# A change to a kernel

A Trainium2 kernel in raw Bass. Each change is traced through the code before it is run; then its result is given, and at the end why.

## The inputs

From the reference program:

~~~python
kernel_name = 'mk_gnn_preln_d2_gnn_r8_077df8'
~~~

The reference program's inputs, by name, type and shape:

~~~text
x: float32 [6250, 256]
src: int32 [206250]
dst: int32 [206250]
edge_attr_10: float32 [206250, 10]
edge_attr_4: float32 [206250, 4]
edge_weight: float32 [206250]
L0_gnn_w1: float32 [256, 256]
L0_gnn_gamma1: float32 [256]
L0_gnn_beta1: float32 [256]
L0_gnn_w2: float32 [256, 256]
L0_gnn_eps_weight: float32 [1]
L0_gnn_gamma_h: float32 [256]
L0_gnn_beta_h: float32 [256]
L1_gnn_w_00_0: float32 [64, 64]
L1_gnn_w_11_0: float32 [64, 64]
L1_gnn_w_01_1: float32 [64, 64]
L1_gnn_w_10_1: float32 [64, 64]
L1_gnn_fc_w1: float32 [10, 64]
L1_gnn_fc_w2: float32 [64, 1]
~~~

## The kernel

This version passes the check below. Parts that the changes do not touch are left out, as marked.

~~~python
import concourse.bass as bass
from concourse import mybir
from concourse.alu_op_type import AluOpType as ALU
from contextlib import ExitStack
N, E, D, MUL = 6250, 206250, 256, 64
P = 128
J = 4
# ... lines 8 to 13 stand in the diff
NPAD = PAIRS * 2 * P
FAR = 8192
CH = 400
NCH = NPAD // CH
LAST = N - (NCH - 1) * CH
TILE_ROOM = 6 * 2 * D
EMB, HID = 10, 64
KROUND = 256
# ... lines 22 to 24 left out
DST_TILES = -(-SB // P)
f32, i32, bf16 = mybir.dt.float32, mybir.dt.int32, mybir.dt.bfloat16
ACT = mybir.ActivationFunctionType
AX = mybir.AxisListType
FEATURES = [MUL + 3 * i for i in range(MUL)] + list(range(MUL)) + [MUL + 3 * i + v for v in (1, 2) for i in range(MUL)]
# ... lines 30 to 33 left out
class Memory:
    def __init__(self, nc, ctx):
        def sb(name, shape, dt=f32):
            return ctx.enter_context(nc.sbuf_tensor(name, shape, dt))
# ... lines 38 to 43 left out
        at = [3 * NPAD]
# ... lines 45 to 48 left out
        self.w_edge = part((SB + 1) * J)
        self.attr = part(SB * J * 4).rearrange("p (t j c) -> p t j c", j=J, c=4)
        self.w1T = part(2 * D).rearrange("p (k o) -> p k o", k=2)
        self.w2T = part(2 * D).rearrange("p (k o) -> p k o", k=2)
        self.emb = part(SLOTS * P).rearrange("p (u e) -> p u e", u=SLOTS)
        self.hid = part(2 * 2 * P).rearrange("p (b q e) -> p b q e", b=2, q=2)
        self.fc1 = part(4 * HID)
# ... lines 56 to 58 left out
        self.rows = sb("rows", [P, SLOTS, J, D])
        self.idx = sb("idx", [P, SLOTS, J], i32)
# ... lines 61 to 64 left out
        self.rel = sb("rel", [P, SB + 1, J])
        self.coef = sb("coef", [P, SB + 1, J, 4])
        self.sel = sb("sel", [P, 2, J, 4, W])
        self.stage = self.coef[:, 0:2 * 5 * 2 * P // (4 * J), :, :].rearrange("p (b x) j c -> p b (x j c)", b=2)\
# ... lines 69 to 74 left out
        self.dst_f, self.dst_z = tiles[:, 0], tiles[:, 1]
# ... lines 76 to 83 left out
        self.rounds_i = sb("rounds_i", [1, 1], i32)
        self.iota0 = sb("iota0", [P, W])
        self.iota = sb("iota", [P, W])
        self.wk = sb("wk", [P, 5, D])
        self.fc2 = sb("fc2", [P, 2])
# ... lines 89 to 91 left out
        self.bn_par = sb("bn_par", [P, 4, 2])
        self.eps_w = sb("eps_w", [P, 1])
# ... lines 94 to 110 left out
        self.ps = [ctx.enter_context(nc.psum_tensor(f"bank{i}", [P, 512], f32)) for i in range(8)]
# ... lines 112 to 117 left out
def sems(nc, ctx, *names):
    return [ctx.enter_context(nc.semaphore(n)) for n in names]
def pair_rows(table, i):
    return table[bass.ds(i * (2 * P), 2 * P), :].rearrange("(a p) f -> p a f", p=P)
def at(i, *steps):
    return isinstance(i, int) and i in steps
def node_pairs(eng, step, peeled=2, unroll=2):
    assert PAIRS % unroll == 1 and peeled % unroll == 0
    for i in range(peeled):
        step(i, i % unroll, i // unroll, i < 2)
    with eng.Fori(peeled // unroll, PAIRS // unroll) as s:
        for b in range(unroll):
            step(unroll * s + b, b, s, False)
    step(PAIRS - 1, 0, PAIRS // unroll, False)
def variance(nc, m, dve, chain, var_ready, mark, i, b, src):
    nc.vector.bn_stats(m.st6[:, b, 0, :], src[:, 0, :])
    nc.vector.bn_stats(m.st6[:, b, 1, :], src[:, 1, :]).then_inc(chain, 1)
    dve.wait_ge(chain, 2 * i + 1)
    dve.sem_inc(mark, 1)
    nc.vector.bn_aggr(m.tmv[:, b, 0, :], m.st6[:, b, 0, :])
    nc.vector.bn_aggr(m.tmv[:, b, 1, :], m.st6[:, b, 1, :]).then_inc(var_ready, 1)
def norm_factors(nc, m, dve, chain, std_ready, ready, i, b, factors_read):
    if factors_read is not None:
        dve.wait_ge(factors_read, i - 1)
    dve.wait_ge(std_ready, i + 1)
    nc.vector.reciprocal(m.rstd[:, b, :], m.std[:, b, :]).then_inc(chain, 1)
    dve.wait_ge(chain, 2 * i + 2)
    nc.vector.scalar_tensor_tensor(m.nmr[:, b, :], m.tmv[:, b, :, 0], -1.0, m.rstd[:, b, :],
                                   ALU.mult, ALU.mult).then_inc(ready, 1)
# ... lines 147 to 163 stand in the diff
        hT_bank = [m.ps[b] for b in range(2)]
        g_bank = [m.ps[2 + b] for b in range(2)]
        gT_bank = [m.ps[4 + b] for b in range(2)]
        spans, bases = m.ps[6], m.ps[7]
        x_t, h_t, xh_t, g_t = m.x_in, m.tile_a[:, 2:4], m.tile_b[:, 0:2], m.tile_b[:, 2:4]
        half = PAIRS // 2
        alpha = (2.0 * MUL) ** -0.5
        @block.sync
        def _(sp):
            def store_g(i, b):
                sp.wait_ge(g_sb, i + 1)
                sp.sem_inc(mark_s, 1)
                sp.dma_start(pair_rows(m.g_tab, i), g_t[:, b]).then_inc(g_out[b], 16)
            def store_xh(i, b):
# ... lines 178 to 192 stand in the diff
                store_g(i, i % 2)
            for sem in (xh_out, g_out):
                sp.wait_ge(sem[0], 16 * (half + 1))
                sp.wait_ge(sem[1], 16 * half)
        @block.vector
        def _(dve):
            steps = [0]
            def link(ins):
                steps[0] += 1
                ins.then_inc(tail, 1)
                dve.wait_ge(tail, steps[0])
# ... lines 204 to 208 left out
            def step(i, u, s, first):
                b = u % 2
                dve.wait_ge(x_in[u], 16 * s + 16)
                variance(nc, m, dve, chain, var_ready, mark_d, i, b, x_t[u])
                norm_factors(nc, m, dve, chain, std_ready, factors, i, b, None if first else h_ready)
                if not at(i, 0):
                    hT_out(i - 1, 1 - b, first or at(i, 2))
                aside(i)
            def aside(i):
                for k in range(DST_TILES):
                    if at(i, k + 1):
                        dve.wait_ge(dst_in[k], 16)
                        link(nc.vector.tensor_copy(m.dst_f[:, k, :], m.dst_f[:, k, :].bitcast(i32)))
                    if at(i, k + 2):
                        link(nc.vector.scalar_tensor_tensor(m.dst_z[:, k, :], m.dst_f[:, k, :], float(FAR),
                                                            m.dst_f[:, k, :], ALU.is_lt, ALU.mult))
                        nc.vector.tensor_reduce(m.colmin[:, k:k + 1], m.dst_f[:, k, :], AX.X, ALU.min)
                    if at(i, k + 3):
                        link(nc.vector.tensor_reduce(m.colspan[:, k:k + 1], m.dst_z[:, k, :], AX.X, ALU.max))
                if at(i, DST_TILES + 3):
                    dve.wait_ge(constants, 3)
                    link(nc.vector.tensor_tensor(m.colspan[:, :], m.colspan[:, :], m.colmin[:, :], ALU.subtract))
                    for k in range(DST_TILES):
                        for diag, col in ((m.diag_span, m.colspan), (m.diag_min, m.colmin)):
                            last = nc.vector.tensor_scalar(diag[:, P * k:P * (k + 1)], m.ident[:, :], col[:, k:k + 1],
                                                           None, ALU.mult)
                    last.then_inc(col_ready, 1)
                if at(i, DST_TILES + 4):
                    dve.wait_ge(small_in, 16 * 5)
                    nc.vector.tensor_scalar_mul(m.fc2[:, :], m.fc2[:, :], SILU_NORM / HID ** 0.5 / NEIGHBOURS ** 0.5)
                    link(nc.vector.tensor_scalar_mul(m.wk[:, :, :], m.wk[:, :, :], alpha))
                    for k, part, column, name in WK_BLOCKS:
                        if name == "w_11_0":
                            block_of_k = m.wk[MUL * part:MUL * (part + 1), k, MUL * column:MUL * (column + 1)]
                            nc.vector.tensor_scalar_mul(block_of_k, block_of_k, 3.0 ** -0.5)
                if at(i, DST_TILES + 5):
                    dve.wait_ge(spread, 1)
                    dve.wait_ge(constants, 5)
                    link(nc.vector.tensor_scalar_min(m.base_bc[:, :], bases[:, 0:DST_TILES * P], float(NPAD - W)))
                    link(nc.vector.tensor_reduce(m.spanmax[:, :], spans[:, 0:DST_TILES * P], AX.X, ALU.max))
                if at(i, DST_TILES + 6):
# ... lines 250 to 256 stand in the diff
                    link(nc.vector.tensor_tensor(m.rel[:, 0:SB, :], m.rel[:, 0:SB, :],
                                                 m.base_bc[:, 0:SB].unsqueeze(2).to_broadcast([P, SB, J]), ALU.subtract))
                    nc.vector.tensor_scalar_add(m.rel[:, SB, :], m.rel[:, 0, :], -float(W))
            node_pairs(dve, step, peeled=12, unroll=4)
# ... lines 261 to 278 stand in the diff
                    act.wait_ge(gT_ready, i - 1)
                    act.wait_ge(g_out[b], 16 * stored)
                nc.scalar.activation(g_t[:, b], g_bank[b][:, :].rearrange("p (a f) -> p a f", a=2), ACT.Copy).then_inc(g_sb, 1)
            def first_addend(i, b):
                act.wait_ge(gT_ready, i + 1)
                act.sem_inc(mark_a, 1)
                nc.scalar.activation(m.agg3[:, 0:2, bass.ds(i * (2 * P), 2 * P)],
                                     gT_bank[b][:, :].rearrange("p (k n) -> p k n", k=2), ACT.Copy,
                                     scale=m.eps_w[:, 0:1]).then_inc(addend, 1)
            def step(i, u, s, first):
                b = u % 2
                root(nc, m, act, var_ready, std_ready, i, b)
                act.wait_ge(factors, i + 1)
                if not first:
                    act.wait_ge(hT_ready, i - 1)
                    act.wait_ge(xh_ready, i - 1)
                for a in range(2):
                    last = nc.scalar.activation(h_t[:, b, a, :], x_t[u][:, a, :], ACT.Relu,
                                                bias=m.nmr[:, b, a:a + 1], scale=m.rstd[:, b, a:a + 1])
                last.then_inc(h_ready, 1)
                if not first:
                    g_evac(i - 2, b, 2 * s + u // 2 - 1, at(i, 2, 3))
                if not (first or at(i, 2)):
                    first_addend(i - 3, 1 - b)
            act.wait_ge(constants, 2)
            act.wait_ge(early_in, 32)
# ... lines 305 to 311 left out
        def _(pe):
            def transpose_h(i, b, first):
# ... lines 314 to 316 left out
                pe.sem_inc(mark_pe, 1)
                for a in range(2):
                    for k in range(2):
                        last = nc.tensor.transpose(hT_bank[b][:, 2 * P * k + P * a:2 * P * k + P * (a + 1)],
                                                   h_t[:, b, a, P * k:P * (k + 1)], m.ident[:, :])
                last.then_inc(hT_ready, 1)
            def multiply(i, b, first):
# ... lines 324 to 326 left out
                pe.sem_inc(mark_pe, 1)
                for a in range(2):
                    for k in range(2):
                        last = nc.tensor.matmul(g_bank[b][:, D * a:D * (a + 1)],
                                                m.hT[:, b, 2 * P * k + P * a:2 * P * k + P * (a + 1)],
                                                m.w1T[:, k, :], start=(k == 0), stop=(k == 1))
                last.then_inc(g_ready, 1)
            def transpose_g(i, b, first):
# ... lines 335 to 337 left out
                pe.sem_inc(mark_pe, 1)
                for a in range(2):
                    for k in range(2):
                        last = nc.tensor.transpose(gT_bank[b][:, 2 * P * k + P * a:2 * P * k + P * (a + 1)],
                                                   g_t[:, b, a, P * k:P * (k + 1)], m.ident[:, :])
                last.then_inc(gT_ready, 1)
            def step(i, u, s, first):
                b = u % 2
                transpose_h(i, b, first)
                if not at(i, 0):
                    multiply(i - 1, 1 - b, first or at(i, 2))
                if not first:
                    transpose_g(i - 2, b, at(i, 2, 3))
                if at(i, DST_TILES + 3):
                    pe.wait_ge(col_ready, 1)
                    nc.tensor.matmul(spans[:, 0:DST_TILES * P], m.ones[:, :], m.diag_span, start=True, stop=True)
                    nc.tensor.matmul(bases[:, 0:DST_TILES * P], m.ones[:, :], m.diag_min, start=True, stop=True).then_inc(spread, 1)
            pe.wait_ge(constants, 4)
            pe.wait_ge(early_in, 32)
            node_pairs(pe, step, peeled=8, unroll=4)
# ... lines 358 to 361 left out
        def _(pool):
            nc.gpsimd.memset(m.dst_f[:, DST_TILES - 1, :], 0.0).then_inc(constants, 1)
            nc.gpsimd.memset(m.eps_bn[:, :], EPS).then_inc(constants, 1)
            nc.gpsimd.memset(m.ident[:, :], 0.0).then_inc(made, 1)
            pool.wait_ge(made, 1)
            nc.gpsimd.affine_select(out=m.ident[:, :], in_=m.ident[:, :], compare_op=ALU.not_equal, fill=1.0,
                                    base=0, pattern=[[-1, P]], channel_multiplier=1).then_inc(constants, 1)
            nc.gpsimd.memset(m.ones[:, :], 1.0).then_inc(constants, 1)
            nc.gpsimd.iota(m.iota0[:, :], pattern=[[1, W]], base=0, channel_multiplier=0,
                           allow_small_or_imprecise_dtypes=True)
            nc.gpsimd.iota(m.thresh[:, :], pattern=[[W, KROUND]], base=W, channel_multiplier=0,
                           allow_small_or_imprecise_dtypes=True).then_inc(constants, 1)
            def step(i, u, s, first):
                b = u % 2
                pool.wait_ge(h_ready, i + 1)
                if not first:
                    pool.wait_ge(xh_out[b], 16 * (2 * s + u // 2))
                pool.sem_inc(mark_p, 1)
                nc.gpsimd.tensor_tensor(xh_t[:, b], x_t[u], h_t[:, b], ALU.add).then_inc(xh_ready, 1)
# ... lines 381 to 392 stand in the diff
    ctx = ExitStack()
    with ctx:
        names = ("idx_landed", "emb_landed", "rows_landed")
        idx_landed, emb_landed, rows_landed = (sems(nc, ctx, *(f"{tag}{n}{u}" for u in range(SLOTS))) for n in names)
        (sel_ready, sums_ready, sums_sb, sumsT_ready, added, hid_ready, hid_sb, rad_ready, rad_sb, chain, mask_ready,
         mark_d, mark_pe, mark_p, mark_s) = sems(nc, ctx, *(tag + n for n in (
             "sel_ready", "sums_ready", "sums_sb", "sumsT_ready", "added", "hid_ready", "hid_sb", "rad_ready",
             "rad_sb", "chain", "mask_ready", "mark_d", "mark_pe", "mark_p", "mark_s")))
        block = ctx.enter_context(nc.Block())
        width = W if first else 4 * W
        sums = [m.ps[b][0:width, 0:D] for b in range(2)]
        sumsT = [m.ps[2 + b][:, 0:3 * W] for b in range(2)]
        hidden = [m.ps[4 + b][:, 0:2 * P] for b in range(2)]
# ... lines 406 to 435 stand in the diff
                    pe.wait_ge(hid_sb, g + SLOTS - 1)
                    pe.sem_inc(mark_pe, 1)
                    for q in range(2):
# ... lines 439 to 445 stand in the diff
                for j in range(J):
                    sel = m.sel0[:, b, j, :] if first else m.sel[:, b, j, :, :].rearrange("p c n -> p (c n)")
                    last = nc.tensor.matmul(sums[b], sel, m.rows[:, u, j, :], start=(j == 0), stop=(j == J - 1))
                last.then_inc(sums_ready, 1)
                if first:
                    pe.wait_ge(hid_sb, g + SLOTS + 1)
                    pe.wait_ge(rad_sb, g + 1)
                    pe.sem_inc(mark_pe, 1)
                    for q in range(2):
                        last = nc.tensor.matmul(radial[b][:, 2 * q:2 * q + 2], m.hid[:, b, q, :], m.fc2[:, :],
                                                start=True, stop=True)
                    last.then_inc(rad_ready, 1)
                pe.wait_ge(added, g + 1)
                pe.sem_inc(mark_pe, 1)
                if first:
                    for j in range(J):
                        nc.tensor.matmul(sumsT[b][:, 2 * W:3 * W], m.ones_b[:, :], m.maskb[:, b, j, :],
                                         start=(j == 0), stop=(j == J - 1))
                pe.wait_ge(sums_sb, g + SLOTS + 1)
                pe.sem_inc(mark_pe, 1)
                if first:
                    for k in range(2):
                        last = nc.tensor.transpose(sumsT[b][:, W * k:W * (k + 1)], sums_out[b][:, P * k:P * (k + 1)],
                                                   m.ident[0:W, 0:W])
                else:
                    for q, (_, (col, _)) in enumerate(PARTS[:4]):
# ... lines 472 to 484 stand in the diff
                    nc.scalar.activation(m.hid[:, b, :, :], hidden[b].rearrange("p (q e) -> p q e", q=2), ACT.Silu,
                                         scale=EMB ** -0.5).then_inc(hid_sb, 1)
                act.wait_ge(sums_ready, g + 1)
                if not first:
                    nc.scalar.activation(sums_out[b][:, D:D + MUL], sums[b][:, MUL:2 * MUL], ACT.Copy)
                nc.scalar.activation(sums_out[b][:, 0:D], sums[b], ACT.Copy).then_inc(sums_sb, 1)
            superblocks(nc, act, m, step)
        @block.vector
        def _(dve):
            dve.sem_inc(added, 2)
            dve.sem_inc(rad_sb, 2)
            def select(t, b, step, masks):
                mask = m.maskb[:, b] if first else m.maskf[:, b]
                rel = m.rel[:, bass.ds(t, 1), :].rearrange("p t j -> p (t j)")
                nc.vector.tensor_tensor(mask, m.iota[:, :].unsqueeze(1).to_broadcast([P, J, W]),
                                        rel.unsqueeze(2).to_broadcast([P, J, W]), ALU.is_equal).then_inc(mask_ready, 1)
                dve.wait_ge(mask_ready, masks + 1)
                if first:
                    w = m.w_edge[:, bass.ds(t * J, J)]
                    nc.vector.tensor_tensor(m.sel0[:, b], mask, w.unsqueeze(2).to_broadcast([P, J, W]),
                                            ALU.mult).then_inc(sel_ready, 1)
                else:
                    c = m.coef[:, bass.ds(t, 1), :, :].rearrange("p t j c -> p (t j) c")
                    nc.vector.tensor_tensor(m.sel[:, b], mask.unsqueeze(2).to_broadcast([P, J, 4, W]),
                                            c.unsqueeze(3).to_broadcast([P, J, 4, W]), ALU.mult).then_inc(sel_ready, 1)
# ... lines 510 to 513 left out
            nc.vector.tensor_copy(m.base_i[:, :], m.base_bc[0:1, 0:SB]).then_inc(chain, 1)
            dve.wait_ge(chain, 1)
            select(0, 0, 0, 0)
            rounds = dve.value_load(m.rounds_i[0:1, 0:1], min_val=1, max_val=KROUND)
            with dve.Fori(0, rounds) as r:
                with dve.Fori(0, STEPS) as i:
                    for u in range(SLOTS):
# ... lines 521 to 523 left out
                        if first:
                            dve.wait_ge(rad_ready, g + 1)
                            dve.sem_inc(mark_d, 1)
                            nc.vector.tensor_tensor(m.coef[:, bass.ds(t, 1), :, :].rearrange("p t j c -> p (t j) c"),
                                                    m.attr[:, bass.ds(t, 1), :, :].rearrange("p t j c -> p (t j) c"),
                                                    radial[b].unsqueeze(2).to_broadcast([P, J, 4]), ALU.mult).then_inc(rad_sb, 1)
# ... lines 530 to 539 left out
                dve.wait_ge(sel_ready, (r + 1) * SB + 1)
                nc.vector.tensor_scalar_add(m.iota[:, :], m.iota[:, :], float(W))
                nc.vector.tensor_scalar(m.base_f[:, :], m.base_f[:, :], float(W), float(NPAD - W),
                                        ALU.add, ALU.min).then_inc(chain, 1)
                dve.wait_ge(chain, 2 * r + 2)
                nc.vector.tensor_copy(m.base_i[:, :], m.base_f[:, :]).then_inc(chain, 1)
                dve.wait_ge(chain, 2 * r + 3)
def batch_factors(nc, m, dve, chain, at0, var_ready, std_ready, gamma, beta):
    for k in range(2):
        last = nc.vector.bn_aggr(m.mv[:, k, :], m.stats[:, k, :, :].rearrange("p c s -> p (c s)"))
    last.then_inc(var_ready, 1)
    dve.wait_ge(std_ready, 1)
    nc.vector.reciprocal(m.scale[:, :], m.tmp2[:, :]).then_inc(chain, 1)
    dve.wait_ge(chain, at0 + 1)
    nc.vector.tensor_tensor(m.scale[:, :], m.scale[:, :], m.bn_par[:, gamma, :], ALU.mult).then_inc(chain, 1)
    dve.wait_ge(chain, at0 + 2)
    nc.vector.tensor_tensor(m.tmp2[:, :], m.mv[:, :, 0], m.scale[:, :], ALU.mult).then_inc(chain, 1)
    dve.wait_ge(chain, at0 + 3)
    return nc.vector.tensor_tensor(m.shift[:, :], m.bn_par[:, beta, :], m.tmp2[:, :], ALU.subtract)
def second_product(nc, m):
    ctx = ExitStack()
    with ctx:
        (relu_ready, mm_ready, out_sb, stats_done, chain, deg_moved, norm_early, norm_late, deg_floor, deg_root, deg_ready, scale_ready, var1, std1,
         var2, std2, mark_d, mark_pe) = sems(nc, ctx, *("p_" + n for n in (
# ... lines 564 to 578 left out
        def _(sp):
# ... lines 580 to 585 left out
            sp.dma_start(m.deg[:, 0:early], m.norm_row[:, 0:early].to_broadcast([P, early])).then_inc(norm_early, 16)
            sp.dma_start(m.deg[:, early:NPAD], m.norm_row[:, early:NPAD].to_broadcast([P, NPAD - early])).then_inc(norm_late, 16)
# ... lines 588 to 592 left out
        def _(pe):
            def step(c, b, first, real):
                pe.wait_ge(relu_ready, c + 1)
                if not first:
                    pe.wait_ge(out_sb, c - 1)
                pe.sem_inc(mark_pe, 1)
                for k in range(2):
                    for q in range(2):
                        last = nc.tensor.matmul(banks[b][k], m.w2T[:, q, P * k:P * (k + 1)],
                                                m.agg3[:, q, bass.ds(c * CH, CH)], start=(q == 0), stop=(q == 1))
                last.then_inc(mm_ready, 1)
            chunks(pe, step)
        @block.scalar
        def _(act):
# ... lines 607 to 611 left out
            def step(c, b, first, real):
                for k in range(2):
                    chunk = m.agg3[:, k, bass.ds(c * CH, CH)]
                    last = nc.scalar.activation(chunk, chunk, ACT.Relu, bias=m.shift[:, k:k + 1], scale=m.scale[:, k:k + 1])
                last.then_inc(relu_ready, 1)
# ... lines 617 to 620 left out
        def _(dve):
            def statistics(c, real):
                for k in range(2):
                    last = nc.vector.bn_stats(m.stats[:, k, bass.ds(c, 1), :].rearrange("p c s -> p (c s)"),
# ... lines 625 to 634 left out
            batch_factors(nc, m, dve, chain, 0, var1, std1, 0, 1).then_inc(scale_ready, 1)
            def step(c, b, first, real):
                if at(c, 0):
                    dve.wait_ge(norm_early, 16)
                if at(c, 1):
                    dve.wait_ge(norm_late, 16)
                dve.wait_ge(mm_ready, c + 1)
                for k in range(2):
                    last = nc.vector.tensor_tensor(m.agg3[:, k, bass.ds(c * CH, CH)], banks[b][k],
                                                   m.deg[:, bass.ds(c * CH, CH)], ALU.mult)
                last.then_inc(out_sb, 1)
                if not at(c, 0):
                    dve.wait_ge(out_sb, c)
                    dve.sem_inc(mark_d, 1)
                    statistics(c - 1, CH)
# ... lines 650 to 654 left out
def between(nc, m):
    ctx = ExitStack()
    with ctx:
        xh_in, x2_out, h2_out = (sems(nc, ctx, *(f"b_{n}{u}" for u in range(4))) for n in ("xh_in", "x2_out", "h2_out"))
        (relu_ready, turned, x2_ready, var_ready, std_ready, factors, h2_ready, chain, mark_pe, mark_a, mark_d, mark_s) = sems(nc, ctx, *("b_" + n for n in (
# ... lines 660 to 664 left out
        def _(sp):
            def store_x2(i, u):
                sp.wait_ge(x2_ready, i + 1)
                sp.sem_inc(mark_s, 1)
                sp.dma_start(pair_rows(m.x2_tab, i), x2[:, u]).then_inc(x2_out[u], 16)
            def store_h2(i, u):
                sp.wait_ge(h2_ready, i + 1)
                sp.sem_inc(mark_s, 1)
                sp.dma_start(pair_rows(m.h2_tab, i), h2[:, u]).then_inc(h2_out[u], 16)
            def step(i, u, s, first):
                if not at(i, *early):
                    sp.wait_ge(x2_ready, i - 3)
                sp.dma_start(xh[:, u], pair_rows(m.xh_tab, i)).then_inc(xh_in[u], 16)
                if not first:
                    store_x2(i - 2, (u - 2) % 4)
                if not at(i, *early):
                    store_h2(i - 4, u)
# ... lines 682 to 690 left out
        def _(act):
            def norm(i, u, stored):
                act.wait_ge(factors, i + 1)
                if stored is not None:
                    act.wait_ge(h2_out[u], 16 * stored)
                    act.sem_inc(mark_a, 1)
                for a in range(2):
                    last = nc.scalar.activation(h2[:, u, a, :], x2[:, u, a, :], ACT.Relu,
                                                bias=m.nmr[:, u % 2, a:a + 1], scale=m.rstd[:, u % 2, a:a + 1])
                last.then_inc(h2_ready, 1)
            def step(i, u, s, first):
                if not first:
                    act.wait_ge(turned, i - 1)
                    act.sem_inc(mark_a, 1)
                for k in range(2):
                    last = nc.scalar.activation(relu[:, u % 2, k, :], m.agg3[:, k, bass.ds(i * (2 * P), 2 * P)], ACT.Relu,
                                                bias=m.shift[:, k:k + 1], scale=m.scale[:, k:k + 1])
                last.then_inc(relu_ready, 1)
                if not first:
                    norm(i - 2, (u - 2) % 4, None if at(i, 2, 3, 4, 5) else s - (u < 2))
                if not at(i, 0):
                    root(nc, m, act, var_ready, std_ready, i - 1, 1 - u % 2)
# ... lines 713 to 717 left out
        def _(pe):
            def step(i, b, s, first):
                pe.wait_ge(relu_ready, i + 1)
                if not first:
                    pe.wait_ge(x2_ready, i - 1)
                pe.sem_inc(mark_pe, 1)
                for a in range(2):
                    for k in range(2):
                        last = nc.tensor.transpose(m.ps[b][:, D * a + P * k:D * a + P * (k + 1)],
                                                   relu[:, b, k, P * a:P * (a + 1)], m.ident[:, :])
                last.then_inc(turned, 1)
            node_pairs(pe, step)
        @block.vector
        def _(dve):
# ... lines 732 to 734 left out
            def step(i, u, s, first):
                b = u % 2
                if not at(i, *early):
                    dve.wait_ge(h2_ready, i - 3)
                    dve.wait_ge(x2_out[u], 16 * s)
                dve.wait_ge(xh_in[u], 16 * s + 16)
                dve.wait_ge(turned, i + 1)
                nc.vector.tensor_tensor(x2[:, u], m.ps[b][:, :].rearrange("p (a f) -> p a f", a=2), xh[:, u],
                                        ALU.add).then_inc(x2_ready, 1)
                if not at(i, 0):
                    factors_of(i - 1, 1 - b, at(i, 1, 2))
                dve.wait_ge(x2_ready, i + 1)
                dve.sem_inc(mark_d, 1)
                variance(nc, m, dve, chain, var_ready, mark_d, i, b, x2[:, u])
            node_pairs(dve, step, peeled=4, unroll=4)
# ... lines 750 to 758 left out
def output(nc, m, out):
    ctx = ExitStack()
    with ctx:
        x2_in = sems(nc, ctx, "o_x2_in0", "o_x2_in1")
        out_s = sems(nc, ctx, "o_out0", "o_out1")
        staged, mm_ready, y_ready, mark_a, mark_pe, mark_p = sems(
# ... lines 765 to 770 stand in the diff
                if not first:
                    sp.wait_ge(y_ready, i - 1)
                sp.dma_start(m.tile_a[:, b], pair_rows(m.x2_tab, i)).then_inc(x2_in[b], 16)
            node_pairs(sp, step)
        @block.scalar
        def _(act):
            def step(i, b, s, first):
                if not first:
                    act.wait_ge(mm_ready, i - 1)
                    act.sem_inc(mark_a, 1)
                nc.scalar.activation(stage[:, b], m.acc[:, :, bass.ds(i * (2 * P), 2 * P)], ACT.Copy).then_inc(staged, 1)
            node_pairs(act, step)
        @block.tensor
        def _(pe):
            def step(i, b, s, first):
                pe.wait_ge(staged, i + 1)
                if not first:
# ... lines 788 to 796 stand in the diff
        def _(dve):
            def step(i, b, s, first):
                dve.wait_ge(x2_in[b], 16 * s + 16)
                dve.wait_ge(mm_ready, i + 1)
                if not first:
                    dve.wait_ge(out_s[b], 16 * s)
                nc.vector.tensor_tensor(m.tile_b[:, b], m.tile_a[:, b], m.ps[b][:, :].rearrange("p (a f) -> p a f", a=2),
                                        ALU.add).then_inc(y_ready, 1)
            node_pairs(dve, step)
        @block.gpsimd
        def _(pool):
            half = PAIRS // 2
            rest = N - (PAIRS - 1) * 2 * P
            def step(i, b, s, first):
                pool.wait_ge(y_ready, i + 1)
                pool.sem_inc(mark_p, 1)
                if isinstance(i, int) and i == PAIRS - 1:
                    assert rest <= P
                    pool.dma_start(out[i * 2 * P:N, :], m.tile_b[0:rest, b, 0, :]).then_inc(out_s[b], 16)
                else:
                    pool.dma_start(pair_rows(out, i), m.tile_b[:, b]).then_inc(out_s[b], 16)
            node_pairs(pool, step)
            pool.wait_ge(out_s[0], 16 * (half + 1))
            pool.wait_ge(out_s[1], 16 * half)
def build(nc, x, idx_rows, dst_rows, emb_rows, out, **w):
# ... lines 822 to 828 stand in the diff
        sweep(nc, m, 2, m.h2_tab, idx_rows, emb_rows)
        output(nc, m, out)
def kernel(x, src, dst, edge_attr_10, edge_attr_4, edge_weight, L0_gnn_w1, L0_gnn_gamma1, L0_gnn_beta1, L0_gnn_w2,
           L0_gnn_eps_weight, L0_gnn_gamma_h, L0_gnn_beta_h, L1_gnn_w_00_0, L1_gnn_w_11_0, L1_gnn_w_01_1,
           L1_gnn_w_10_1, L1_gnn_fc_w1, L1_gnn_fc_w2):
    import numpy as np
    import concourse.bacc as bacc
    from concourse.bass_utils import run_bass_kernel_spmd
    def superblocked(a, fill=0):
        a = np.asarray(a).reshape(E, -1)
        a = np.pad(a, ((0, SB * SB_EDGES - E), (0, 0)), constant_values=fill)
        return a.reshape(SB, P, J, -1)
    def by_partition(a, again=True):
        if again:
            a = np.concatenate([a, a[:1]], axis=0)
        return np.swapaxes(a, 0, 1).reshape(P, -1)
    def halves(v):
        v = np.asarray(v)
        return np.swapaxes(v.reshape(2, P, -1), 0, 1)
    dst4 = superblocked(dst, FAR)
    fc1 = np.zeros((J * EMB, J * HID), np.float32)
    for j in range(J):
        fc1[EMB * j:EMB * (j + 1), HID * j:HID * (j + 1)] = L1_gnn_fc_w1
    fc2 = np.zeros((P, 2), np.float32)
    for j in range(2):
        fc2[HID * j:HID * (j + 1), j:j + 1] = L1_gnn_fc_w2
    weights = {"w_00_0": L1_gnn_w_00_0, "w_11_0": L1_gnn_w_11_0, "w_01_1": L1_gnn_w_01_1, "w_10_1": L1_gnn_w_10_1}
    wk = np.zeros((P, 5, D), np.float32)
    for k, part, column, name in WK_BLOCKS:
# ... lines 858 to 864 stand in the diff
        "edge_attr_4": by_partition(superblocked(edge_attr_4), again=False),
        "edge_weight": by_partition(superblocked(edge_weight)),
        "w1T": halves(np.asarray(L0_gnn_w1).T[FEATURES, :]),
        "w2T": halves(np.asarray(L0_gnn_w2).T[:, FEATURES]),
        "bn_par": np.stack([halves(v)[..., 0] for v in (
            L0_gnn_gamma1, L0_gnn_beta1, np.asarray(L0_gnn_gamma_h)[FEATURES], np.asarray(L0_gnn_beta_h)[FEATURES])], axis=1),
        "eps": np.asarray(L0_gnn_eps_weight).reshape(1, 1),
        "fc1": fc1, "fc2": fc2, "wk": wk,
# ... lines 873 to 875 left out
    for name, a in arrays.items():
        a = np.ascontiguousarray(a)
        given[f"in_{name}"] = a
        args[name] = nc.dram_tensor(f"in_{name}", a.shape, mybir.dt.from_np(a.dtype), kind="ExternalInput").ap()
    out = nc.dram_tensor("out_y", (N, D), f32, kind="ExternalOutput").ap()
    build(nc, out=out, **args)
    r = run_bass_kernel_spmd(nc, [given], core_ids=[0])
    return np.ascontiguousarray(r.results[0]["out_y"][:, np.argsort(FEATURES)])
~~~

## The check

Each version is built for the chip and then run in the instruction-level simulator with its race detector on. The run must end, and the outputs must be finite and agree with the reference within bounds. A version can fail by a data race, a semaphore race, a deadlock, NaN or inf, wrong values, a read of memory that it has not written, or a refusal by the build. The simulator fills memory that was never written with NaN and refuses most reads of bytes that still belong to an earlier tile. The race detector takes semaphore waits and drains, with what follows from them, as order. Queue order serves between TensorE's matmuls and transposes, except in the row-tile case below; on another engine it does not order a compute instruction's write after an earlier compute instruction's read, whatever the distance. It also counts as data races, when nothing orders them, two engines on one PSUM bank and 32-partition quadrant, reads included; two matmuls from different row tiles of one tiling mode into one bank and quadrant; and two Pool instructions in which different Q7 cores both read or both write the same 16 partitions, the cores being counted from each operand's start partition. A wait on an engine's compute instruction covers its earlier compute instructions. Most reads of SBUF or PSUM bytes last written under another tensor's name are refused, padding included.

## Change 1, to the kernel above

~~~diff
--- before.py
+++ after.py
@@ -8,6 +8,7 @@
 SB_EDGES = P * J
 SLOTS = 4
 SB = -(-(-(-E // SB_EDGES)) // SLOTS) * SLOTS
+REAL_SB = -(-E // SB_EDGES)
 STEPS = SB // SLOTS
 W = 32
 PAIRS = -(-N // (2 * P))
@@ -147,17 +148,17 @@
 def root(nc, m, act, var_ready, std_ready, i, b):
     act.wait_ge(var_ready, i + 1)
     nc.scalar.activation(m.std[:, b, :], m.tmv[:, b, :, 1], ACT.Sqrt, bias=m.eps_bn[:, 0:1]).then_inc(std_ready, 1)
-def prepare(nc, m, w, x, dst_rows):
+def prepare(nc, m, w, x, idx_rows, dst_rows):
     ctx = ExitStack()
     with ctx:
         x_in = sems(nc, ctx, *(f"n_x_in{b}" for b in range(4)))
         dst_in = sems(nc, ctx, *(f"n_dst_in{k}" for k in range(DST_TILES)))
         g_out = sems(nc, ctx, "n_g_out0", "n_g_out1")
         xh_out = sems(nc, ctx, "n_xh_out0", "n_xh_out1")
-        (constants, small_in, early_in, table_in, made, col_ready, spread, chain, tail, var_ready, std_ready,
+        (constants, small_in, early_in, rel_in, table_in, made, col_ready, spread, chain, tail, var_ready, std_ready,
          factors, h_ready, xh_ready, hT_ready, hT_sb, g_ready, g_sb, gT_ready, addend, mark_a, mark_d, mark_pe,
          mark_p, mark_s) = sems(nc, ctx, *("n_" + n for n in (
-             "constants", "small_in", "early_in", "table_in", "made", "col_ready", "spread",
+             "constants", "small_in", "early_in", "rel_in", "table_in", "made", "col_ready", "spread",
              "chain", "tail", "var_ready", "std_ready", "factors", "h_ready", "xh_ready", "hT_ready", "hT_sb",
              "g_ready", "g_sb", "gT_ready", "addend", "mark_a", "mark_d", "mark_pe", "mark_p", "mark_s")))
         block = ctx.enter_context(nc.Block())
@@ -178,15 +179,40 @@
                 sp.wait_ge(xh_ready, i + 1)
                 sp.sem_inc(mark_s, 1)
                 sp.dma_start(pair_rows(m.xh_tab, i), xh_t[:, b]).then_inc(xh_out[b], 16)
+            def tables(i):
+                if at(i, 0):
+                    sp.dma_start(m.w1T, w["w1T"]).then_inc(early_in, 16)
+                    sp.dma_start(m.eps_w[:, :], w["eps"].to_broadcast([P, 1])).then_inc(early_in, 16)
+                if at(i, 3):
+                    sp.wait_ge(constants, 1)
+                    for k in range(DST_TILES):
+                        rows = min(P, SB - P * k)
+                        sp.dma_start(m.dst_f[0:rows, k, :].bitcast(i32), dst_rows[P * k:P * k + rows, :]).then_inc(dst_in[k], 16)
+                if at(i, 4):
+                    sp.dma_start(m.rel[:, :, :].rearrange("p t j -> p (t j)").bitcast(i32), w["dst_slots"]).then_inc(rel_in, 16)
+                if at(i, 5):
+                    for to, name in ((m.w2T, "w2T"), (m.bn_par[:, :, :], "bn_par"), (m.wk[:, :, :], "wk"),
+                                     (m.fc1[0:J * EMB, :], "fc1"), (m.fc2[:, :], "fc2")):
+                        sp.dma_start(to, w[name]).then_inc(small_in, 16)
+                if at(i, 6):
+                    sp.dma_start(m.w_edge, w["edge_weight"]).then_inc(table_in, 16)
+                    sp.dma_start(m.idx[:, :, :], idx_rows[0:SLOTS, :, :].rearrange("t p j -> p t j")).then_inc(table_in, 16)
+                for k in range(4):
+                    if at(i, 8 + k):
+                        n = SB // 4
+                        sp.dma_start(m.attr[:, n * k:n * (k + 1)].rearrange("p t j c -> p (t j c)"),
+                                     w["edge_attr_4"][:, n * k * 4 * J:n * (k + 1) * 4 * J]).then_inc(table_in, 16)
             def step(i, u, s, first):
                 if not at(i, 0, 1, 2, 3):
                     sp.wait_ge(xh_ready, i - 3)
                 sp.dma_start(x_t[u], pair_rows(x, i)).then_inc(x_in[u], 16)
+                tables(i)
                 if not first:
                     store_xh(i - 2, u % 2)
                 if not at(i, 0, 1, 2, 3):
                     store_g(i - 4, u % 2)
-            node_pairs(sp, step, peeled=4, unroll=4)
+            node_pairs(sp, step, peeled=12, unroll=4)
+            sp.wait_ge(table_in, 16 * 6)
             for i in range(PAIRS - 4, PAIRS):
                 if i >= PAIRS - 2:
                     store_xh(i, i % 2)
@@ -250,7 +276,7 @@
                     link(nc.vector.tensor_scalar(m.thresh[:, :], m.thresh[:, :], m.spanmax[:, 0:1], None, ALU.is_le))
                     link(nc.vector.tensor_reduce(m.rounds_f[:, :], m.thresh[:, :], AX.X, ALU.add))
                     nc.vector.tensor_scalar_add(m.rounds_i[0:1, :], m.rounds_f[0:1, :], 1.0)
-                    dve.wait_ge(table_in, 48)
+                    dve.wait_ge(rel_in, 16)
                     rel = m.rel[:, :, :].rearrange("p t j -> p (t j)")
                     link(nc.vector.tensor_copy(rel, rel.bitcast(i32)))
                 if at(i, DST_TILES + 7):
@@ -261,18 +287,6 @@
             hT_out(PAIRS - 1, 0, False)
         @block.scalar
         def _(act):
-            act.dma_start(m.w1T, w["w1T"]).then_inc(early_in, 16)
-            act.dma_start(m.eps_w[:, :], w["eps"].to_broadcast([P, 1])).then_inc(early_in, 16)
-            act.wait_ge(constants, 1)
-            for k in range(DST_TILES):
-                rows = min(P, SB - P * k)
-                act.dma_start(m.dst_f[0:rows, k, :].bitcast(i32), dst_rows[P * k:P * k + rows, :]).then_inc(dst_in[k], 16)
-            act.dma_start(m.rel[:, :, :].rearrange("p t j -> p (t j)").bitcast(i32), w["dst_slots"]).then_inc(table_in, 16)
-            act.dma_start(m.w_edge, w["edge_weight"]).then_inc(table_in, 16)
-            act.dma_start(m.attr.rearrange("p t j c -> p (t j c)"), w["edge_attr_4"]).then_inc(table_in, 16)
-            for to, name in ((m.w2T, "w2T"), (m.bn_par[:, :, :], "bn_par"), (m.wk[:, :, :], "wk"),
-                             (m.fc1[0:J * EMB, :], "fc1"), (m.fc2[:, :], "fc2")):
-                act.dma_start(to, w[name]).then_inc(small_in, 16)
             def g_evac(i, b, stored, first):
                 act.wait_ge(g_ready, i + 1)
                 if not first:
@@ -381,12 +395,18 @@
             node_pairs(pool, step, peeled=4, unroll=4)
             nc.gpsimd.memset(m.ones_b[:, :], 1.0)
             nc.gpsimd.memset(m.deg, 0.0)
-def superblocks(nc, eng, m, body):
+def superblocks(nc, eng, m, body, peel_last=False):
     rounds = eng.value_load(m.rounds_i[0:1, 0:1], min_val=1, max_val=KROUND)
     with eng.Fori(0, rounds) as r:
-        with eng.Fori(0, STEPS) as i:
+        def step(i, u):
+            unfilled = REAL_SB <= SB - SLOTS + u
+            body(r * SB + i * SLOTS + u, i * SLOTS + u, u, r * STEPS + i, r * (STEPS - unfilled) + i)
+        with eng.Fori(0, STEPS - peel_last) as i:
             for u in range(SLOTS):
-                body(r * SB + i * SLOTS + u, i * SLOTS + u, u, r * STEPS + i)
+                step(i, u)
+        if peel_last:
+            for u in range(SLOTS):
+                step(STEPS - 1, u)
 def sweep(nc, m, layer, table, idx_rows, emb_rows):
     first = layer == 1
     tag = f"e{layer}_"
@@ -406,30 +426,39 @@
         radial = [m.ps[6 + b][:, 0:J] for b in range(2)]
         sums_out = [(m.agg_sb0 if first else m.agg_sb)[0:width, b, :] for b in range(2)]
         accs = m.agg3 if first else m.acc
+        padding = range(REAL_SB, SB)
         @block.sync
         def _(sp):
-            def step(g, t, u, n):
-                sp.wait_ge(sums_sb, g + 1)
-                sp.sem_inc(mark_s, 1)
-                sp.dma_start(m.idx[:, u, :], idx_rows[bass.ds(t, 1), :, :].rearrange("t p j -> p (t j)")).then_inc(idx_landed[u], 16)
+            for u in range(SLOTS):
+                sp.sem_inc(idx_landed[u], 16)
+            def step(g, t, u, n, f):
                 if first:
                     sp.wait_ge(hid_sb, g + 1)
                     sp.sem_inc(mark_s, 1)
                     sp.dma_start(m.emb[0:J * EMB, u, :], emb_rows[bass.ds(t, 1), :, :].rearrange("t k e -> k (t e)")).then_inc(emb_landed[u], 16)
+                sp.wait_ge(sums_sb, g + 1 + SLOTS)
+                sp.sem_inc(mark_s, 1)
+                sp.dma_start(m.idx[:, u, :], idx_rows[bass.ds(t + SLOTS, 1), :, :].rearrange("t p j -> p (t j)")).then_inc(idx_landed[u], 16)
             superblocks(nc, sp, m, step)
+            rounds = sp.value_load(m.rounds_i[0:1, 0:1], min_val=1, max_val=KROUND)
+            for u in range(SLOTS):
+                sp.wait_ge(idx_landed[u], rounds * (16 * STEPS) + 16)
+                sp.sem_inc(mark_s, 1)
         @block.gpsimd
         def _(pool):
-            def step(g, t, u, n):
+            def step(g, t, u, n, f):
+                if at(t, *padding):
+                    return
                 pool.wait_ge(idx_landed[u], 16 * n + 16)
                 pool.sem_inc(mark_p, 1)
                 for j in range(J):
                     pool.indirect_dma_start(out=m.rows[:, u, j, :], out_offset=None, in_=table,
                                             in_offset=bass.IndirectOffsetOnAxis(ap=m.idx[:, u, j:j + 1], axis=0),
                                             bounds_check=N - 1, oob_is_err=False).then_inc(rows_landed[u], 16)
-            superblocks(nc, pool, m, step)
+            superblocks(nc, pool, m, step, peel_last=True)
         @block.tensor
         def _(pe):
-            def step(g, t, u, n):
+            def step(g, t, u, n, f):
                 b = u % 2
                 if first:
                     pe.wait_ge(emb_landed[u], 16 * n + 16)
@@ -439,7 +468,11 @@
                         last = nc.tensor.matmul(hidden[b][:, P * q:P * (q + 1)], m.fc1[0:J * EMB, P * q:P * (q + 1)],
                                                 m.emb[0:J * EMB, u, :], start=True, stop=True)
                     last.then_inc(hid_ready, 1)
-                pe.wait_ge(rows_landed[u], 16 * J * (n + 1))
+                if at(t, *padding):
+                    pe.wait_ge(idx_landed[u], 16 * n + 16)
+                    pe.sem_inc(mark_pe, 1)
+                else:
+                    pe.wait_ge(rows_landed[u], 16 * J * (f + 1))
                 pe.wait_ge(sel_ready, g + 1)
                 pe.wait_ge(sums_sb, g + SLOTS - 1)
                 pe.sem_inc(mark_pe, 1)
@@ -472,13 +505,13 @@
                         last = nc.tensor.transpose(m.ps[2 + b][:, P * q:P * (q + 1)],
                                                    sums_out[b][:, MUL * col:MUL * (col + 2)], m.ident[:, :])
                 last.then_inc(sumsT_ready, 1)
-            superblocks(nc, pe, m, step)
+            superblocks(nc, pe, m, step, peel_last=True)
         @block.scalar
         def _(act):
             act.sem_inc(sums_sb, SLOTS)
             if first:
                 act.sem_inc(hid_sb, SLOTS)
-            def step(g, t, u, n):
+            def step(g, t, u, n, f):
                 b = u % 2
                 if first:
                     act.wait_ge(hid_ready, g + 1)
@@ -765,6 +798,7 @@
             nc, ctx, "o_staged", "o_mm", "o_y", "o_mark_a", "o_mark_pe", "o_mark_p")
         block = ctx.enter_context(nc.Block())
         stage = m.stage
+        wk = m.wk[:, :, :].rearrange("p k (c o) -> p k c o", o=MUL)
         @block.sync
         def _(sp):
             def step(i, b, s, first):
@@ -788,9 +822,10 @@
                     pe.wait_ge(y_ready, i - 1)
                 pe.sem_inc(mark_pe, 1)
                 for a in range(2):
-                    for n, (k, c0, c1) in enumerate(((1, 0, P), (0, P, D), (2, MUL, 3 * MUL), (3, MUL, D), (4, 0, P))):
-                        last = nc.tensor.matmul(m.ps[b][:, D * a + c0:D * a + c1], stage[:, b, k, P * a:P * (a + 1)],
-                                                m.wk[:, k, c0:c1], start=(n == 0), stop=(n == 4))
+                    y = m.ps[b][:, D * a:D * (a + 1)].rearrange("p (c o) -> p c o", o=MUL)
+                    for n, (k, c, every) in enumerate(((1, 0, 1), (0, 2, 1), (2, 1, 1), (3, 1, 2), (4, 0, 1))):
+                        last = nc.tensor.matmul(y[:, c:c + every + 1:every, :], stage[:, b, k, P * a:P * (a + 1)],
+                                                wk[:, k, c:c + every + 1:every, :], start=(n == 0), stop=(n == 4))
                 last.then_inc(mm_ready, 1)
             node_pairs(pe, step)
         @block.vector
@@ -822,7 +857,7 @@
     ctx = ExitStack()
     with ctx:
         m = Memory(nc, ctx)
-        prepare(nc, m, w, x, dst_rows)
+        prepare(nc, m, w, x, idx_rows, dst_rows)
         sweep(nc, m, 1, m.g_tab, idx_rows, emb_rows)
         second_product(nc, m)
         between(nc, m)
@@ -858,7 +893,7 @@
         wk[MUL * part:MUL * (part + 1), k, MUL * column:MUL * (column + 1)] = weights[name]
     arrays = {
         "x": np.pad(np.asarray(x)[:, FEATURES], ((0, NPAD - N), (0, 0))),
-        "idx_rows": superblocked(src)[..., 0],
+        "idx_rows": np.concatenate([superblocked(src)[..., 0], superblocked(src)[:SLOTS, :, :, 0]]),
         "dst_rows": dst4.reshape(SB, SB_EDGES),
         "dst_slots": by_partition(dst4),
         "emb_rows": superblocked(edge_attr_10).transpose(0, 2, 3, 1).reshape(SB, J * EMB, P),
~~~

### Trace

1. The diff in order.
 - `REAL_SB` is added.
 - `prepare` gains `idx_rows` and semaphore `rel_in`.
 - The table loads move from the `act` queue to `tables(i)` on `sp`, `sp` peels 12, and `sp` waits `table_in` for 96. `m.idx` is first loaded here.
 - The DVE waits `rel_in` instead of `table_in` 48, and the scalar block loses its DMAs and `wait_ge(constants, 1)`.
 - `superblocks` gains `peel_last` and a fifth argument `f`.
 - `sweep`: idx loads run four steps ahead, Pool skips the padding superblock, and PE waits `idx_landed` there.
 - `output`: matmul operands become block views of `m.ps[b]` and `wk`.
 - Host: `idx_rows` is extended by its first four superblocks.

2. Constants. 206250/512 rounds up to 403, so `REAL_SB` = 403, `SB` = 404, `STEPS` = 101, `DST_TILES` = 4 and `PAIRS` = 25. `padding` is {403}. For `node_pairs`, 25 % 4 = 1 and 12 % 4 = 0, so the assert holds. `Fori(3, 6)` follows, then step 24. All of `tables(0..11)` falls on Python ints.

3. Could `prepare` deadlock, since DVE step 1 waits `dst_in[0]`, which `sp` now issues at its step 3?
 - `sp` step 0 loads x, then `early_in`. Steps 1 and 2 load x. Step 2 then runs `store_xh(0)`, needing `xh_ready` 1.
 - That needs only pair 0: DVE `variance` and `norm_factors(0)`, ACT after `constants` 2 and `early_in` 32, then Pool. `aside(0)` waits on nothing.
 - `sp` step 3 waits `constants` 1 and issues the dst loads before `store_xh(1)`. DVE step 1 computes its factors before `aside(1)`, so both sides advance.

4. Later `sp` steps.
 - Step 4: `xh_ready` 1, rel load, `store_xh(2)`, then `store_g(0)`. The last needs `g_evac(0)` in ACT step 2, which needs PE `multiply(0)`, fed by `hT_out(0)` in DVE step 1, ahead of its aside.
 - Step 5 issues the five small loads; DVE wants 80 at step 8.
 - DVE wants `rel_in` at step 10, issued at step 4. Step 6 needs `store_g(2)` from ACT step 4, whose `g_out[0]` wait of 16 is met by `store_g(0)`.
 Each DMA wait points at an `sp` step that needs only earlier DVE work; no cycle forms.

5. Completion counts. `early_in`: 2 DMAs, wait 32. `small_in`: 5, wait 80. `rel_in`: 1, wait 16. `table_in`: w_edge, idx and four attr pieces, 6, wait 96. Each wait asks for the full total. The attr pieces are n = 101 superblocks, 101·16 = 1616 columns each, 6464 in all. The `dst_f` tail tile is zeroed by Pool before `constants` 1, and `sp` waits for that before overwriting 20 rows.

6. Loop arithmetic. With `peel_last`, the inner loop runs 0..99 and the peeled pass gives int t = 400..403. `unfilled` is 403 <= 400+u, true only for u = 3, so f = 100r + i there and 101r + i elsewhere. Slot 3 is gathered for i = 0..99 each round. At r = 1, i = 0, f+1 = 101 matches the 101st gather group. Sync, Pool, PE and ACT steps all accept `f`; the DVE has its own loop.

7. idx pipeline. Each `idx_landed[u]` starts with a 16 from `sp.sem_inc`, standing for the data loaded in `prepare`, which `sp` saw land (96) before that block ended. At step g, `sp` waits `sums_sb` g+5; with the initial 4 that means step g is evacuated. Then it loads t+4.
 - g = 0: Pool passed 16, gathered, PE waited rows, ACT evacuated, and only then is idx slot 0 overwritten.
 - Next use, n = 1, waits 32, exactly that DMA.
 - Last: t+4 reaches 407, and the table has 408 rows. Rows 404..407 repeat 0..3, serving the next round and the second layer.
 `m.idx` is its own tensor, and no printed line outside prepare and the sweeps writes it.

8. Can the padding step leave two idx increments unordered? At t = 403 Pool neither waits nor gathers. PE waits `idx_landed[3]` for 16n+16 (1616 in round 0) before its sums; `sums_sb` then releases the next idx DMA. So that load is ordered after the one for 403, both as a write and as an increment. The final `sp` waits are rounds·1616+16, equal to 16 plus 101 DMAs per round.

9. Rows. Gather g overwrites `m.rows[:, u]` after idx g, itself issued after sums g-4, so the earlier matmul reads are done. At padding, PE reads the rows of t = 399, finite and landed: PE waited on them earlier. The selector there is zero: dst is FAR = 8192, base is clamped to 6368, so rel is 1824, far above iota for a few rounds, and the padded edge weight and attributes are zero too. The contribution is finite times zero.

10. emb. `sp` loads emb g after `hid_sb` g+1, meaning hidden g-4 is read, then blocks for sums g. Could PE need emb g+1 before sums g is evacuated? PE step g reads only emb g, and ACT step g evacuates sums without it, so this is slower but free of a cycle.

11. Output matmuls. Old column ranges against new blocks: (1,0,1) = 0:128, (0,2,1) = 128:256, (2,1,1) = 64:192, (4,0,1) = 0:128, all equal. (3,1,2) is blocks 1 and 3, where before it was 64:256 with block 2. Is `wk[3]` block 2 zero? `WK_BLOCKS` is left out. By `FEATURES`, block 1 holds scalars and blocks 0, 2, 3 hold vector components. The named products need 1+3 scalar and 3+3 vector row blocks, ten in all, or counts 4, 2, 2, 2 for blocks 1, 0, 2, 3. The pairs {0,1}, {2,3}, {1,2}, {1,3}, {0,1} give exactly that, so dropping block 2 loses only zeros.

12. PSUM. Each output stays in one bank, with two runs of 64 fp32 (128 columns) and a moving operand of the same shape. The n = 0 start clears the bank's bits; n = 1 then overwrites its columns and later ones add. The second half's start clears bits, not the first half's finished data, per the Trainium skill's PSUM page.

13. Weighing. No fault was met. The riskiest new access is the idx prefetch around the skipped superblock, closed by PE's `wait_ge(idx_landed[u], 16 * n + 16)` and the four rows appended to `idx_rows`. Residual doubt lies in the unseen `WK_BLOCKS` and in stepped views. The forecast is a pass.

Verdict before the run: it passes the check (chance of passing: 87 in 100).

### Result

The version passed the check.

## Why change 1 passed

A near version failed with a data race:

~~~text
RaceCondition: Single-core race (core 0)
WRITE(idx) without proper synchronization with prior op WRITE(idx) that updates e1_idx_landed3 to 1616, but this WRITE only waited on e1_idx_landed3 >= 1600. Both are SDMA packets (numbered per (queue, engine) ring, over the whole run, in the order their producers registered them): prior is packets on HWDGE queue of SP (qSPDynamicHW) engines 0,1,2,3,4,5,6,7,8,9,10,11,12,13,14,15 (#892 on engine 0); current is packets on HWDGE queue of SP (qSPDynamicHW) engines 0,1,2,3,4,5,6,7,8,9,10,11,12,13,14,15 (#900 on engine 0): same ring (engine 0), but no packet from #892 up to (not including) #900 carr [cut]
[cut]
~~~

From that version to this one:

~~~diff
--- before.py
+++ after.py
@@ -469,5 +469,8 @@
                                                 m.emb[0:J * EMB, u, :], start=True, stop=True)
                     last.then_inc(hid_ready, 1)
-                if not at(t, *padding):
+                if at(t, *padding):
+                    pe.wait_ge(idx_landed[u], 16 * n + 16)
+                    pe.sem_inc(mark_pe, 1)
+                else:
                     pe.wait_ge(rows_landed[u], 16 * J * (f + 1))
                 pe.wait_ge(sel_ready, g + 1)
~~~

The riskiest place is the skipped padding superblock, slot 3 at t = 403. Pool returns at `if at(t, *padding)`, so it makes no wait on `idx_landed[3]` there. The step still has an idx load behind it: sync at t = 399 loads row 403. That is the hundredth load of slot 3 in the sweep, and it takes the semaphore from 1600 to 1616, the initial 16 included. At t = 403 sync loads row 407 into the same bytes, after `sp.wait_ge(sums_sb, g + 1 + SLOTS)`.

That `sums_sb` wait orders the two loads only if the sums depended on the first one. In this version PE runs `pe.wait_ge(idx_landed[u], 16 * n + 16)`. In round 0, n = 100 gives 1616, and the evacuation then carries that order to sync.

The near version lacked this branch. Its last wait on that semaphore before the second load was Pool's at n = 99, 1600. The message names exactly this: a `WRITE(idx)` that updates `e1_idx_landed3` to 1616, and a later one that "only waited on e1_idx_landed3 >= 1600".

The deciding rule comes from the message and from the Trainium skill's DMA page: a shared ring does not order two writes, and a wait for the first one's full semaphore count does. In the other steps Pool's wait, the gathers and PE's `rows_landed` wait form the chain.

The trace in hindsight. Step 8 decided it: it named the unwaited load at t = 403, gave 1616 for round 0 and followed the order through PE and `sums_sb`. The near run confirms that this wait is needed. The recounts agree: 6 table DMAs give 96, slot 3 has 100 gathers per round, rows reach 407, and rel is 6368 against 8192, or 1824.

Step 11 rested on the left-out `WK_BLOCKS`; its count of ten blocks is an inference. The pass settles, for the check's inputs, that dropping block 2 of the fourth product costs nothing. It also settles that the build accepts the stepped matmul views. How those views run on a chip is not run.

To carry over. To carry over, as a check: when a consumer step is skipped but the prefetch feeding its buffer still runs, check that some engine still waits for that load's full semaphore count and that this order is carried to the engine that issues the next load into the same bytes before it issues it, since one DMA queue does not order the two writes.
